# A change to a kernel

A Trainium2 kernel in raw Bass. Each change is traced through the code before it is run; then its result is given, and at the end why.

## The inputs

From the reference program:

~~~python
kernel_name = 'mk_gps_d1_gnn_r32_6e814c'
~~~

The reference program's inputs, by name, type and shape:

~~~text
x: float32 [3125, 256]
src: int32 [50000]
dst: int32 [50000]
L0_gnn_W: float32 [8, 256, 256]
L0_gnn_att_src: float32 [8, 256]
L0_gnn_att_dst: float32 [8, 256]
L0_gnn_bias_gat: float32 [8, 256]
L0_gnn_gate_weights: float32 [8]
L0_gnn_ln_gamma: float32 [256]
L0_gnn_ln_beta: float32 [256]
L0_gnn_Wo: float32 [256, 256]
L0_gnn_bo: float32 [256]
L0_mix_w_norm1: float32 [256]
L0_mix_w_qkv: float32 [256, 768]
L0_mix_w_out: float32 [256, 256]
L0_mix_b_out: float32 [256]
L0_mix_w_norm2: float32 [256]
L0_ffn_gate_w: float32 [256, 16]
L0_ffn_gate_b: float32 [16]
L0_ffn_w1: float32 [16, 256, 512]
L0_ffn_b1: float32 [16, 512]
L0_ffn_w2: float32 [16, 512, 256]
L0_ffn_b2: float32 [16, 256]
L0_ffn_gamma: float32 [256]
L0_ffn_beta: float32 [256]
~~~

## The kernel

This version passes the check below. Parts that the changes do not touch are left out, as marked.

~~~python
from contextlib import ExitStack
import concourse.bass as bass
from concourse import mybir
P = 128
N, D, H = 3125, 256, 8
KD = D // P
NT = -(-N // P)
NP = NT * P
LAST = N - (NT - 1) * P
NE = 50000
CHUNKS = -(-NE // P)
DW = P // H
WINDOWS = -(-N // DW)
STEPS = CHUNKS + WINDOWS - 1
G, HG = 16, 8
GROUPS = -(-STEPS // G)
SJ = -(-(GROUPS * G) // P)
SP_ = SJ * P
ONE, AS = D, D + 1
RW = 272
DST_PAD = 4080
# ... lines 22 to 28 stand in the diff
E, F, FK = 16, 512, 512 // P
TILES = (2 * N + E * (P - 1)) // P
SLOTS = TILES * P
PART = NP + P
# ... lines 33 to 35 left out
I32, U32 = mybir.dt.int32, mybir.dt.uint32
# ... lines 37 to 39 left out
ds = bass.ds
class Count:
    def __init__(self, sem, n=1, base=0):
        self.sem, self.n, self.base = sem, n, base
    def at(self, t, k=None):
        return self.base + t * self.n + (self.n if k is None else k)
    def again(self, tiles):
        return Count(self.sem, self.n, self.at(tiles - 1))
    def then(self, tiles, n=1):
        return Count(self.sem, n, self.at(tiles - 1))
def wait(eng, count, t, k=None):
    v = count.at(t, k)
    if not isinstance(v, int) or v > 0:
        eng.wait_ge(count.sem, v)
def pipeline(eng, n, stages, U=2, extra=2, between=None):
# ... lines 55 to 58 left out
        for lag, stage in stages:
# ... lines 60 to 70 left out
        for lag, stage in stages:
# ... lines 72 to 74 left out
def tile(T, t, lo, hi):
    return T[:, t, lo:hi] if isinstance(t, int) else T[:, ds(t, 1), lo:hi].rearrange("p t f -> p (t f)")
def col(T, t, n=1):
    return T[:, t * n:t * n + n] if isinstance(t, int) else T[:, ds(t * n, n)]
def row(T, t):
    return T[t * P:(t + 1) * P, :] if isinstance(t, int) else T[ds(t * P, P), :]
def at_row(ap):
    return bass.IndirectOffsetOnAxis(ap=ap, axis=0)
class Line:
    def __init__(self, sem):
        self.sem, self.n = sem, 0
# ... lines 86 to 88 left out
    def do(self, ins):
        ins.then_inc(self.sem, 1)
        self.n += 1
        self.eng.wait_ge(self.sem, self.n)
class Loads:
    def __init__(self, sem):
        self.sem, self.n = sem, 0
    def expect(self, n):
        self.n += n
    def wait(self, eng, but=0):
        eng.wait_ge(self.sem, 16 * (self.n - but))
def build(nc, a, out):
    with ExitStack() as top:
        def dram(name, shape, dt=F32):
            return nc.dram_tensor(name, shape, dt, kind="Internal").ap()
        def sb(name, shape, dt=F32, ctx=top):
            return ctx.enter_context(nc.sbuf_tensor(name, shape, dt))
        def ps(ctx, name, shape=(P, 512)):
            return ctx.enter_context(nc.psum_tensor(name, list(shape), F32))
        def sem(name):
            return top.enter_context(nc.semaphore(name))
        node_rows = dram("node_rows", (NP, RW))
# ... lines 111 to 124 stand in the diff
        o += 2 * E
        minus, same_head = cst[:, o:o + P], cst[:, o + P:o + 2 * P]
# ... lines 127 to 134 stand in the diff
        slot = sb("slot", [P, 2, NT], U32)
        wts = sb("wts", [P, 2, NT])
        expert_of = sb("expert_of", [1, TILES], I32)
        row_of = sb("row_of", [1, TILES], I32)
# ... lines 139 to 153 left out
        s_gate = sem("s_gate")
        edge_ctx = ExitStack()
        srcT = sb("srcT", [P, CHUNKS], U32, edge_ctx)
# ... lines 157 to 162 stand in the diff
        flag_rows = dram("flag_rows", (SP_ * H, P + 1))
        rowc = sb("rowc", [P, 2, SJ], U32, edge_ctx)
        with ExitStack() as ctx:
            C1 = CHUNKS - 1
            end_i = sb("end_i", [1, C1], I32, ctx)
            ends = sb("ends", [1, 3, C1], ctx=ctx)
            junk = sb("junk", [P, C1], ctx=ctx)
            may_go = sb("may_go", [1, CHUNKS], ctx=ctx)
# ... lines 171 to 177 stand in the diff
            sc = sb("sc", [P, 4, SJ], ctx=ctx)
            flagged = sem("flagged")
            tab = sb("tab", [P, SJ, 3, P], ctx=ctx)
            chunk_row = sb("chunk_row", [1, 2, SP_], I32, ctx)
            s_chunk_row = sem("s_chunk_row")
            end_ready, ends_ps, rows_ready, steps_in, steps_ps = sem("end_ready"), sem("ends_ps"), sem("rows_ready"), sem("steps_in"), sem("steps_ps")
# ... lines 184 to 211 left out
            pE, pW = pT[0], pT[1]
# ... lines 213 to 220 left out
            with nc.Block() as block:
                @block.sync
                def _(sp):
                    sp.dma_start(cst[:, :], a["cst"][:, :]).then_inc(consts.sem, 16)
# ... lines 225 to 234 left out
                    def store(t, c, r):
                        wait(sp, a_sb, t)
                        sp.sem_inc(s_gate, 1)
                        wait(sp, copied, t)
                        sp.sem_inc(s_gate, 1)
                        sp.dma_start(row(node_rows, t), tile(xna, t, 0, RW)).then_inc(moves.sem, 16)
                    def store_flags(t, c, r):
                        if isinstance(t, int) and 7 <= t < 7 + SJ:
                            j = t - 7
                            sp.wait_ge(flagged, 1)
                            sp.dma_start(flag_rows[j * P * H:(j + 1) * P * H, :].rearrange("(p h) e -> p h e", h=H),
                                         flags[:, j, :].unsqueeze(1).to_broadcast([P, H, P + 1])).then_inc(moves.sem, 16)
# ... lines 247 to 251 left out
                def _(pool):
# ... lines 253 to 255 left out
                    for j in range(SJ):
                        pool.indirect_dma_start(gsd[:, j, :], None, a["dst_chunk"][:, :], at_row(rowc[:, 0, j:j + 1])).then_inc(s_gsd, 16)
                    pool.wait_ge(s_gsd, 16 * SJ)
# ... lines 259 to 266 stand in the diff
                    act.dma_start(attT[:, :, :, :], a["att_T"][:, :, :, :]).then_inc(s_att, 16)
# ... lines 268 to 289 left out
                    def exps(t, c, r):
# ... lines 291 to 294 left out
                    def vs(t, c, r):
                        wait(act, kv_done, t - 2)
                        act.sem_inc(s_gate, 1)
                        for g in range(KD):
                            act.activation(vv[:, c, g, 0:P], pV[c][:, g * P:(g + 1) * P], ACT.Copy, scale=col(rr, t)).then_inc(v_sb.sem, 1)
# ... lines 300 to 306 left out
                    pipeline(act, NT, [(3, qTs), (0, copies), (1, exps), (1, vs)])
                @block.tensor
                def _(pe):
                    consts.wait(pe)
# ... lines 311 to 320 stand in the diff
                        if h % 2 == 0 and j >= 8:
# ... lines 322 to 373 left out
                def _(dve):
# ... lines 375 to 392 left out
                    dve.sem_inc(rows_ready, 1)
# ... lines 394 to 397 left out
                    line.do(dve.tensor_scalar(place_of[:, :], step_no[:, 0:2], -1.0, float(WINDOWS - 1), ALU.mult, ALU.add))
                    for j in range(2):
                        line.do(dve.tensor_scalar(junk[:, :], pW[:, 0:C1], place_of[:, j:j + 1], None, ALU.is_le, ALU.add, accum_out=cnt[:, j:j + 1]))
# ... lines 401 to 411 stand in the diff
                            dve.bn_stats(tile(st6, t, 0, 6), tile(xna, t, 0, D)).then_inc(v_stat, 1)
# ... lines 413 to 420 left out
                    dve.sem_inc(v_stat, 1)
# ... lines 422 to 427 left out
                    dve.wait_ge(v_stat, NT + 3)
# ... lines 429 to 435 stand in the diff
                        wait(dve, copied, t - 2)
                        dve.tensor_scalar(xs[:, c, :], tile(xna, t, 0, D), col(mean, t), col(rs, t), ALU.subtract, ALU.mult).then_inc(normed.sem, 1)
                    def elu(t, c, r):
                        wait(dve, elu_e, t)
                        dve.tensor_scalar(mz[:, c, :], pQ[c][:, :], col(rr, t), 0.0, ALU.mult, ALU.max).then_inc(qk_sb.sem, 1)
# ... lines 441 to 447 left out
                    def flag_turns():
# ... lines 449 to 451 left out
                    def flag_values():
                        dve.tensor_scalar(flags[:, :, :], turns[:, :, :], -BIG, None, ALU.mult).then_inc(flagged, 1)
                        line.do(dve.tensor_tensor(sc[:, 0, :], gsd[:, :, 1], cs[:, 3, :], ALU.subtract))
                    def step_codes():
# ... lines 456 to 458 left out
                    def step_joins():
# ... lines 460 to 462 left out
                    def step_planes(j):
                        def part():
                            dve.tensor_scalar(tab[:, j, 0, :], gsd[:, j, 1:P + 1], cs[:, 3, j:j + 1], None, ALU.subtract)
                            dve.tensor_scalar(tab[:, j, 1, :], ones, sc[:, 2, j:j + 1], None, ALU.mult)
                            dve.tensor_scalar(tab[:, j, 2, :], ones, sc[:, 3, j:j + 1], None, ALU.mult).then_inc(tabs, 1)
# ... lines 468 to 474 stand in the diff
                                if i == 0:
                                    line.do(dve.tensor_scalar(step_tab[:, g, G], by_step[:, j, :, G - 1], 1.0, None, ALU.add))
# ... lines 477 to 483 stand in the diff
                            parts[t - FIRST]()
                    pipeline(dve, NT, [(0, norm), (2, elu), (0, tables)], extra=FIRST + len(parts) - 2)
# ... lines 486 to 503 left out
        MW = HG * (H + 1)
        top_rows = dram("top_rows", (GROUPS * G, DW * MW + H + 1))
        with ExitStack() as ctx:
# ... lines 507 to 510 left out
            V2, V3, VA, PB = 2, 3, 2, 4
# ... lines 512 to 516 left out
            flg = sb("flg", [P, V2, P + 1], ctx=ctx)
# ... lines 518 to 520 left out
            after = sb("after", [P, P], ctx=ctx)
# ... lines 522 to 531 left out
            topd = sb("topd", [P, V2, 2, MW], ctx=ctx)
            pw = sb("pw", [P, 2, HG, P], ctx=ctx)
            acc = sb("acc", [P, VA, HG, D + 2], ctx=ctx)
            dall = sb("dall", [P, SP_], ctx=ctx)
            bg = acc[:, :, :, :].rearrange("p v s f -> p (v s f)")[:, 0:H * D].rearrange("p (h f) -> p h f", h=H)
# ... lines 537 to 543 stand in the diff
            mdT = flat[:, SP_:3 * SP_].rearrange("p (j d i h) -> p j d i h", d=DW, i=2, h=H)
# ... lines 545 to 550 left out
            mix_rows = dram("mix_rows", (NP, D))
# ... lines 552 to 555 left out
            hx = sb("hx", [P, 2, D], ctx=ctx)
            s_x2 = [sem(f"s_x2{c}") for c in range(2)]
            num_ps, on_sb, onT_ps, onT_sb, h_ps = Count(sem("num_ps")), Count(sem("on_sb"), 3), Count(sem("onT_ps")), Count(sem("onT_sb")), Count(sem("h_ps"))
            rms, mixed = Count(sem("rms")), Count(sem("mixed"))
            gam = sb("gam", [P, 2, KD], ctx=ctx)
            betaR = mix_a[:, KD * D:KD * D + KD * P].rearrange("p (k f) -> p k f", k=KD)
            v_cw, cw_ps = sem("v_cw"), sem("cw_ps")
# ... lines 563 to 569 stand in the diff
            lm_in, chain_ps, share, rs_ps = qk_sb.then(NT), a_sb.then(NT, 2), Count(sem("share"), 2), kv_done.then(NT)
            turned, p_in, tl_in = Count(sem("turned"), 2), Count(sem("p_in")), qT_ps.then(NT)
            td_in_ps, td_in = Count(sem("td_in_ps")), qT_sb.then(NT)
            pw_in, prod, acced, den_in = Count(sem("pw_in"), 2), Count(sem("prod"), G, 1 + AHEAD * G), Count(sem("acced"), G), Count(sem("den_in"))
            md_ps, md_sb = Count(sem("md_ps")), Count(sem("md_sb"))
            UPTO, CHAIN, AFTER, CARRY, TOP, LESS, SCALE, KEEP, LASTS = range(1, 10)
            def groups(stages):
                for tau in range(GROUPS + max(lag for lag, _ in stages)):
                    for lag, stage in stages:
                        if 0 <= tau - lag < GROUPS:
                            stage(tau - lag)
            def node_tile(stage):
# ... lines 582 to 589 stand in the diff
                def _(pool):
                    for j in range(SJ):
                        pool.indirect_dma_start(gad[:, j, :], None, ad_rows.rearrange("(w d) h -> w (d h)", d=DW), at_row(rowc[:, 1, j:j + 1])).then_inc(s_gad, 16)
                    def landed(k):
                        pool.wait_ge(s_rows[k % len(s_rows)], 16 * (k // len(s_rows) + 1))
                        pool.sem_inc(fetched, 1)
# ... lines 596 to 608 left out
                def _(dve):
# ... lines 610 to 659 left out
                    def top_lasts(g):
                        wait(dve, p_in, g)
                        wait(dve, td_in_ps, g - V2)
                        dve.tensor_tensor(topl[:, g % V2, :, 0:H], tl_ps.rearrange("p (s h) -> p s h", h=H), steps_of(lastT, g).unsqueeze(2).to_broadcast([P, G, H]),
                                          ALU.mult).then_inc(stat.sem, 1)
                    def spread(i):
                        def stage(g):
                            wait(dve, p_in, g)
                            wait(dve, prod, g - 1, (i + 1) * HG)
                            s = slice(i * HG, (i + 1) * HG)
                            dve.tensor_tensor(pw[:, i, :, :].rearrange("p s (d h) -> p s d h", h=H), pexp[:, g % V2, s, :].unsqueeze(2).to_broadcast([P, HG, DW, H]),
                                              eq[:, g % V3, s, :].unsqueeze(3).to_broadcast([P, HG, DW, H]), ALU.mult).then_inc(pw_in.sem, 1)
                        return stage
                    def accumulate(s):
# ... lines 674 to 680 stand in the diff
                                dve.wait_ge(acced.sem, n)
                            if s == 0:
                                wait(dve, stat, g, KEEP)
                            before = acc[:, k % VA, s % HG - 1, 0:D + 1] if s % HG else acc[:, (k - 1) % VA, HG - 1, 0:D + 1]
                            dve.scalar_tensor_tensor(out=acc[:, k % VA, s % HG, 0:D + 1], in0=before, scalar=rsc[:, g % V2, s:s + 1],
                                                     in1=pO[n % PB][:, 0:D + 1], op0=ALU.mult, op1=ALU.add).then_inc(acced.sem, 1)
# ... lines 687 to 750 left out
                def _(act):
                    def copy_as(g):
                        at = nc.values_load_multi_w_load_instructions(step_tab[0:1, g, 0:G], engines=(mybir.EngineType.Activation,), min_val=0, max_val=RING - 1,
# ... lines 754 to 756 left out
                        act.sem_inc(s_gate, 1)
                        wait(act, z_ps, g - V2)
# ... lines 759 to 764 stand in the diff
                        act.activation(eqT[:, g % V2, :, :], eq_ps.rearrange("p (i e) -> p i e", i=2), ACT.Copy).then_inc(eqT_sb.sem, 1)
                    def fifth(g):
# ... lines 767 to 769 left out
                    def last_max(g):
                        wait(act, stat, g, UPTO)
                        wait(act, chain_ps, g - V2, 1)
                        act.activation(lastm[:, g % V2, :], own_step, ACT.Copy, scale=upto[:, g % V2, P - 1:P]).then_inc(lm_in.sem, 1)
                    def shrink(g):
                        wait(act, stat, g, LESS)
# ... lines 776 to 779 left out
                    def exps(g):
# ... lines 781 to 783 left out
                    def last_flags(g):
                        wait(act, td_in_ps, g - V2)
                        act.activation(topl[:, g % V2, :, H], steps_of(lastT, g), ACT.Copy).then_inc(tl_in.sem, 1)
                    def copy_top(g):
                        wait(act, td_in_ps, g)
                        if g >= V2:
                            act.wait_ge(s_top, 16 * (g - 1))
                        act.activation(topd[:, g % V2, :, :], td_ps.rearrange("p (i c) -> p i c", i=2), ACT.Copy).then_inc(td_in.sem, 1)
                    def keep_den(i):
                        def stage(g):
                            k = 2 * g + i
                            wait(act, acced, g, (i + 1) * HG)
                            act.activation(dall[:, k * HG:(k + 1) * HG], acc[:, k % VA, :, D], ACT.Copy).then_inc(den_in.sem, 1)
                        return stage
                    @node_tile
                    def copy_on(t):
# ... lines 800 to 802 left out
                    def mean_square(t):
# ... lines 804 to 806 left out
                    @node_tile
                    def copy_h(t):
# ... lines 809 to 816 stand in the diff
                    def eq_turn(g):
# ... lines 818 to 846 left out
                    def tops(g):
# ... lines 848 to 853 left out
                    at = [None] * 4
                    def product(lo, hi):
                        def stage(g):
# ... lines 857 to 908 left out
                    wait(pe, acced, GROUPS - 1)
                    for i in (1, 0):
                        wait(pe, md_sb, 1 - i) if i == 0 else wait(pe, den_in, 2 * GROUPS - 1)
# ... lines 912 to 915 left out
                def _(sp):
# ... lines 917 to 919 left out
                    sp.dma_start(gam[:, 1, :], a["ln_beta"][:, :]).then_inc(consts.sem, 16)
# ... lines 921 to 964 stand in the diff
        x2 = sb("x2", [P, NT, D], ctx=node_ctx)
        al = sb("al", [P, 2, NT, H], ctx=node_ctx)
        with ExitStack() as ctx:
# ... lines 968 to 972 left out
            mdg = sb("mdg", [P, NT, 2, H], ctx=ctx)
# ... lines 974 to 980 stand in the diff
            tj = sb("tj", [1, 2, TILES, E], ctx=ctx)
# ... lines 982 to 989 left out
            AG = sb("AG", [P, 2, H, D], ctx=ctx)
# ... lines 991 to 1010 left out
            pA = [ps(ctx, f"pa{i}") for i in range(4)]
# ... lines 1012 to 1018 stand in the diff
            xt = sb("xt", [P, 2, D], ctx=ctx)
            hw_in = Count(sem("hw_in"))
            s_xt, x_sum = [sem(f"s_xt{c}") for c in range(2)], Count(sem("x_sum"), 4)
            picked, rank_ps, placed, pick_kept, y_moved = Count(sem("picked"), 10), Count(sem("rank_ps")), Count(sem("placed"), 5), Count(sem("pick_kept")), Count(sem("y_moved"))
            lg_ps, lg_in, xg_in, xo_in, y_kept = (Count(sem(n)) for n in ("lg_ps", "lg_in", "xg_in", "xo_in", "y_kept"))
            def norm_counts(name):
                return [Count(sem(name + "_sum")), Count(sem(name + "_mom"), 2), Count(sem(name + "_std")), Count(sem(name + "_inv")), Count(sem(name + "_out"))]
            r_sum, r_mom, r_std, r_inv, r_out = r_norm = norm_counts("res")
            y_sum, y_mom, y_std, y_inv, y_out = y_norm = norm_counts("y")
            def clear(eng, half):
                eng.wait_ge(zero_in, 1)
                eng.wait_ge(free_in, 1)
                for e in range(half, E, 3):
                    first = eng.value_load(free_row[0:1, e:e + 1], min_val=0, max_val=E * PART - P)
                    eng.dma_start(xs_rows[ds(first, P), :], zero[:, :]).then_inc(s_scat[0] if half == 2 else cleared, 16)
            with nc.Block() as block:
                @block.sync
                def _(sp):
                    sp.dma_start(wn2[:, :], a["mix_w_norm2"].partition_broadcast(P)).then_inc(consts.sem, 16)
                    sp.wait_ge(s_mdw, 32)
                    sp.dma_start(md_win.rearrange("(j p d) m -> p j (d m)", p=P, d=DW), mdw[:, :, :]).then_inc(moves.sem, 16)
                    moves.expect(1)
# ... lines 1041 to 1048 stand in the diff
                    sp.dma_start(jn[:, :], a["tile_no"][:, :]).then_inc(consts.sem, 16)
                    def store(t, c, r):
                        wait(sp, xo_in, t)
                        sp.dma_start(row(x2_rows, t), xo[:, c, :]).then_inc(s_xo[c], 16)
                    def load_x(t, c, r):
                        wait(sp, x_sum, t - 2)
# ... lines 1055 to 1061 stand in the diff
                    sp.wait_ge(cleared, 16 * (E - len(range(2, E, 3))))
                @block.gpsimd
                def _(pool):
# ... lines 1065 to 1078 stand in the diff
                        pool.tensor_tensor(xg[:, c, :], tile(xna, t, 0, D), gwb[:, :], ALU.add).then_inc(xg_in.sem, 1)
                    def with_x(t, c, r):
                        if isinstance(t, int) and t == 0:
# ... lines 1082 to 1087 left out
                        pool.sem_inc(s_gate, 1)
                        pool.tensor_tensor(tile(x2, t, 0, D), tile(x2, t, 0, D), hw[:, c, :], ALU.add).then_inc(x_sum.sem, 1)
                        wait(pool, x_sum, t, 3)
                        pool.sem_inc(s_gate, 1)
                        pool.tensor_tensor(tile(x2, t, 0, D), tile(x2, t, 0, D), xt[:, c, :], ALU.add).then_inc(x_sum.sem, 1)
                    def with_beta(t, c, r):
# ... lines 1094 to 1097 left out
                    def scatter(t, c, r):
                        wait(pool, placed, t)
                        wait(pool, y_moved, t)
# ... lines 1101 to 1107 stand in the diff
                @block.scalar
                def _(act):
# ... lines 1110 to 1133 left out
                    def root(i, counts):
                        def stage(t, c, r):
                            wait(act, counts[1], t)
                            act.activation(st[:, c, i, 7:8], st[:, c, i, 7:8], ACT.Sqrt, bias=eps[:, 0:1]).then_inc(counts[2].sem, 1)
# ... lines 1138 to 1165 left out
                def _(pe):
# ... lines 1167 to 1175 left out
                    def weigh(lo, hi):
                        def stage(t, c, r):
                            if lo == 0:
                                wait(pe, r_sum, t - 1)
                            for i in range(lo, hi):
                                wait(pe, (aT_a, aT_v)[i % 2], t, i // 2 + 1)
                                for k in range(4):
                                    n = 4 * i + k
                                    mm = pe.matmul(pW[:, 0:D], aT[:, c, n, :], W[:, n % KD, n // KD, :], start=(n == 0), stop=(n == H * KD - 1))
                            if hi == 4:
                                mm.then_inc(w_ps.sem, 1)
# ... lines 1187 to 1220 left out
                def _(dve):
                    def neighbours(lo, hi):
                        def stage(t, c, r):
                            if lo == 0:
                                dve.wait_ge(s_AG[c], (r + 1) * 16)
                                wait(dve, own_in, t)
                            for h in range(lo, hi):
                                ins = dve.scalar_tensor_tensor(out=own[:, c, h, :], in0=AG[:, c, h, :], scalar=al[:, 0, t, h:h + 1] if isinstance(t, int) else al[:, 0, ds(t, 1), h:h + 1].rearrange("p t h -> p (t h)"),
                                                               in1=own[:, c, h, :], op0=ALU.mult, op1=ALU.add)
                            if hi == H:
                                ins.then_inc(agg_in.sem, 1)
# ... lines 1232 to 1247 left out
                    def stats(i, counts):
                        def stage(t, c, r):
                            wait(dve, counts[0], t)
                            dve.sem_inc(s_gate, 1)
                            dve.bn_stats(st[:, c, i, 0:6], source(i, t, c)).then_inc(counts[1].sem, 1)
                        return stage
                    def moments(i, counts):
                        def stage(t, c, r):
                            wait(dve, counts[1], t, 1)
                            dve.sem_inc(s_gate, 1)
                            dve.bn_aggr(st[:, c, i, 6:8], st[:, c, i, 0:6]).then_inc(counts[1].sem, 1)
                        return stage
                    def inverse(i, counts):
                        def stage(t, c, r):
                            wait(dve, counts[2], t)
                            dve.reciprocal(st[:, c, i, 7:8], st[:, c, i, 7:8]).then_inc(counts[3].sem, 1)
                        return stage
                    def normalise(i, counts):
                        def stage(t, c, r):
                            wait(dve, counts[3], t)
                            if i:
                                wait(dve, yT_ps, t - 2)
                                wait(dve, y_kept, t - 2)
                            dve.tensor_scalar(yt[:, c, :] if i else res[:, c, :], source(i, t, c), st[:, c, i, 6:7], st[:, c, i, 7:8],
                                              ALU.subtract, ALU.mult).then_inc(counts[4].sem, 1)
# ... lines 1273 to 1277 left out
                    def top(i):
                        def stage(t, c, r):
# ... lines 1280 to 1301 left out
                    def place(i):
                        def stage(t, c, r):
# ... lines 1304 to 1390 left out
        with ExitStack() as ctx:
            U = 6
# ... lines 1393 to 1430 left out
            with nc.Block() as block:
                @block.sync
                def _(sp):
# ... lines 1434 to 1452 left out
                    def store(t, c, r):
                        wait(sp, o_in, t)
                        sp.dma_start(row(out, t), o[:, c % 2, :]).then_inc(s_out[c % 2], 16)
# ... lines 1456 to 1506 left out
                def _(dve):
# ... lines 1508 to 1528 left out
                    def add_expert(k):
                        def stage(t, c, r):
                            if k == 0:
                                dve.wait_ge(s_g[c], (r + 1) * 32)
                            else:
                                wait(dve, v_in, t, 1)
                            w = wts[:, k, t:t + 1] if isinstance(t, int) else wts[:, k, ds(t, 1)]
                            dve.scalar_tensor_tensor(out=v[:, c, :], in0=g[:, c, k, :], scalar=w, in1=v[:, c, :] if k else tile(y_all, t, 0, D), op0=ALU.mult, op1=ALU.add).then_inc(v_in.sem, 1)
# ... lines 1537 to 1560 left out
                def _(pool):
                    def store(j, c, r):
                        wait(pool, ye_sb, j)
                        pool.sem_inc(s_gate, 1)
                        pool.dma_start(row(ys_rows, j), ye[:, c % 2, :]).then_inc(s_ye[c % 2], 16)
# ... lines 1566 to 1568 left out
                    for t in range(NT):
                        wait(pool, v_in, t - VU)
                        for k in range(2):
                            pool.indirect_dma_start(g[:, t % VU, k, :], None, ys_rows[:, :], at_row(slot[:, k, t:t + 1])).then_inc(s_g[t % VU], 16)
        experts_ctx.close()
def constants():
# ... lines 1575 to 1588 stand in the diff
    g = {k: np.asarray(v) for k, v in inputs.items()}
    x = np.zeros((NP, D), g["x"].dtype)
# ... lines 1591 to 1618 left out
~~~

## The check

Each version is built for the chip and then run in the instruction-level simulator with its race detector on. The run must end, and the outputs must be finite and agree with the reference within bounds. A version can fail by a data race, a semaphore race, a deadlock, NaN or inf, wrong values, a read of memory that it has not written, or a refusal by the build. The simulator fills memory that was never written with NaN and refuses most reads of bytes that still belong to an earlier tile. The race detector takes semaphore waits and drains, with what follows from them, as order. Queue order serves between TensorE's matmuls and transposes, except in the row-tile case below; on another engine it does not order a compute instruction's write after an earlier compute instruction's read, whatever the distance. It also counts as data races, when nothing orders them, two engines on one PSUM bank and 32-partition quadrant, reads included; two matmuls from different row tiles of one tiling mode into one bank and quadrant; and two Pool instructions in which different Q7 cores both read or both write the same 16 partitions, the cores being counted from each operand's start partition. A wait on an engine's compute instruction covers its earlier compute instructions. Most reads of SBUF or PSUM bytes last written under another tensor's name are refused, padding included.

## Change 1, to the kernel above

~~~diff
--- before.py
+++ after.py
@@ -22,7 +22,7 @@
 RING, FLY, LEAD, AHEAD = 55, 4, 192, 2
 PARTS = 4
 HP = HG // PARTS
-TAB = 20
+TAB = 21
 BIG = 1e30
 QH = 8
 HD = D // QH
@@ -111,14 +111,12 @@
         ad_rows = dram("ad_rows", (NP, H))
         x2_rows = dram("x2_rows", (NP, D))
         xs_rows, ys_rows = dram("xs_rows", (E * PART + 2 * P, D)), dram("ys_rows", (SLOTS, D))
-        agg_rows = dram("agg_rows", (GROUPS * G, P, D))
-        cst = sb("cst", [P, 4 * P + 16 + SJ + 2 * NT + 1 + HG * H + 2 * E + 2 * P + G + 4])
-        ident, tri, ones, same_win = (cst[:, i * P:(i + 1) * P] for i in range(4))
-        o = 4 * P
+        agg_win = dram("agg_win", (NP // DW, P, D))
+        cst = sb("cst", [P, 3 * P + 16 + SJ + HG * H + 2 * E + 2 * P + G + 4 + SP_ // G])
+        ident, tri, ones = (cst[:, i * P:(i + 1) * P] for i in range(3))
+        o = 3 * P
         iota16, step_no = cst[:, o:o + 16], cst[:, o + 16:o + 16 + SJ]
         o += 16 + SJ
-        tile_win, dst_no = cst[:, o:o + 2 * NT].rearrange("p (j t) -> p j t", t=NT), cst[:, o + 2 * NT:o + 2 * NT + 1]
-        o += 2 * NT + 1
         same_step = cst[:, o:o + HG * H].rearrange("p (s h) -> p s h", h=H)
         o += HG * H
         from_end, part_row = cst[:, o:o + E], cst[:, o + E:o + 2 * E]
@@ -127,8 +125,8 @@
         o += 2 * P
         own_step, slot_code = cst[:, o:o + G], cst[:, o + G:o + G + 1]
         is_node, spare_row = cst[:, o + G + 1:o + G + 2], cst[:, o + G + 2:o + G + 4]
+        group_start = cst[0:1, cst.shape[1] - SP_ // G:cst.shape[1]]
         eps = sb("eps", [P, 3])
-        last_row = sb("last_row", [P, NT], U32)
         last_step = sb("last_step", [P, 2], U32)
         picks = sb("picks", [P, NT, REC])
         used = sb("used", [P, E])
@@ -157,6 +155,9 @@
         step_tab = sb("step_tab", [1, SP_ // G, TAB], I32, edge_ctx)
         free_at = sb("free_at", [1, CHUNKS], I32, edge_ctx)
         step_chunk = dram("step_chunk", (2, SP_), I32)
+        win_last = dram("win_last", (2, P), I32)
+        win_end = sb("win_end", [1, WINDOWS], I32, edge_ctx)
+        win_slot = sb("win_slot", [1, WINDOWS], I32, edge_ctx)
         stepT = sb("stepT", [P, 4, SP_], ctx=edge_ctx)
         dlocT, lastT, keepT, joinT = (stepT[:, i, :] for i in range(4))
         firstT = sb("firstT", [P, SP_], ctx=edge_ctx)
@@ -171,7 +172,8 @@
             cs = sb("cs", [P, 6, SJ], ctx=ctx)
             cnt = sb("cnt", [P, 2], ctx=ctx)
             place_of = sb("place_of", [P, 2], ctx=ctx)
-            by_tile = sb("by_tile", [P, 2, NT], ctx=ctx)
+            places = sb("places", [1, 2, SP_ // G], ctx=ctx)
+            halves = sb("halves", [1, 2, 2, SP_ // G], I32, ctx)
             gsd = sb("gsd", [P, SJ, P + 2], I32, ctx)
             turns = sb("turns", [P, SJ, P + 1], ctx=ctx)
             flags = sb("flags", [P, SJ, P + 1], ctx=ctx)
@@ -259,8 +261,11 @@
                     with nc.allow_non_contiguous_dma(reason="a word of each step"):
                         pool.dma_start(step_chunk[0, :].rearrange("(p j) -> p j", j=SJ), rowc[:, 0, :].bitcast(I32)).then_inc(s_chunk_row, 16)
                         pool.dma_start(step_chunk[1, :].rearrange("(p j) -> p j", j=SJ), gsd[:, :, P + 1]).then_inc(s_chunk_row, 16)
-                    pool.wait_ge(s_chunk_row, 32)
+                        pool.wait_ge(steps_in, 1)
+                        pool.dma_start(win_last.rearrange("j p -> p j"), last_step[:, :].bitcast(I32)).then_inc(s_chunk_row, 16)
+                    pool.wait_ge(s_chunk_row, 48)
                     pool.dma_start(chunk_row[:, :, :], step_chunk.rearrange("(o i) n -> o i n", o=1)).then_inc(s_chunk_row, 16)
+                    pool.dma_start(win_end[:, :], win_last.rearrange("(o j) p -> o (j p)", o=1)[:, 0:WINDOWS]).then_inc(s_chunk_row, 16)
                 @block.scalar
                 def _(act):
                     consts.wait(act)
@@ -311,10 +316,6 @@
                     pe.wait_ge(end_ready, 1)
                     pe.matmul(pE[:, 0:C1], ones[0:1, :], ends[:, 1, :], start=True, stop=True).then_inc(ends_ps, 1)
                     pe.matmul(pW[:, 0:C1], ones[0:1, :], ends[:, 0, :], start=True, stop=True).then_inc(ends_ps, 1)
-                    pe.wait_ge(steps_in, 1)
-                    for j in range(2):
-                        mm = pe.matmul(pE[:, 448:448 + NT], same_win, by_tile[:, j, :], start=(j == 0), stop=(j == 1))
-                    mm.then_inc(steps_ps, 1)
                     pe.wait_ge(s_W, 32)
                     for j in range(2 * H):
                         k, h = j // H, j % H
@@ -401,11 +402,7 @@
                     line.do(dve.tensor_tensor(cnt[:, :], cnt[:, :], place_of[:, :], ALU.add))
                     line.do(dve.tensor_scalar(cnt[:, :], cnt[:, :], float(STEPS - 1), 0.0, ALU.min, ALU.max))
                     line.do(dve.tensor_copy(last_step[:, :], cnt[:, :]))
-                    for j in range(2):
-                        line.do(dve.tensor_scalar(by_tile[:, j, :], tile_win[:, j, :], cnt[:, j:j + 1], None, ALU.mult))
                     dve.sem_inc(steps_in, 1)
-                    dve.wait_ge(steps_ps, 1)
-                    line.do(dve.tensor_scalar(last_row[:, :], pE[:, 448:448 + NT], float(DW), dst_no, ALU.mult, ALU.add))
                     for j in range(5):
                         dve.wait_ge(s_x[j], 16)
                         for t in range(5 * j, 5 * j + 5):
@@ -429,7 +426,7 @@
                     dve.wait_ge(s_wq, 48)
                     line.do(dve.tensor_reduce(gmx[:, 0:1], gw[:, :], AX.X, ALU.max))
                     dve.tensor_scalar(gmx[:, 0:1], gmx[:, 0:1], -1.0, None, ALU.mult).then_inc(v_gw, 1)
-                    dve.wait_ge(steps_ps, 2)
+                    dve.wait_ge(steps_ps, 1)
                     dve.tensor_copy(V[:, :, :].rearrange("p k (i h) -> p k h i", i=2), pq[:, 0:4 * H].rearrange("p (k h i) -> p k h i", h=H, i=2)).then_inc(v_W, 1)
                     def norm(t, c, r):
                         wait(dve, xT_ps, t - 2)
@@ -468,7 +465,7 @@
                         return part
                     def chunk_part(i, lo, hi):
                         def part():
-                            dve.wait_ge(s_chunk_row, 48)
+                            dve.wait_ge(s_chunk_row, 80)
                             by_step = chunk_row[:, i, :].rearrange("o (q s j) -> o j q s", s=G, j=SJ)
                             for j in range(lo, hi):
                                 g = slice(j * P // G, (j + 1) * P // G)
@@ -477,7 +474,21 @@
                                 else:
                                     line.do(dve.tensor_copy(step_tab[:, g, 0:G], by_step[:, j, :, :]))
                         return part
-                    parts = [flag_turns, flag_values, step_codes, step_joins, *(step_planes(j) for j in range(SJ)), chunk_part(0, 0, SJ), chunk_part(1, 0, 3), chunk_part(1, 3, SJ)]
+                    def window_ends():
+                        dve.wait_ge(s_chunk_row, 80)
+                        line.do(dve.tensor_scalar(win_slot[:, :], win_end[:, :], 2 * HG - 1, None, ALU.bitwise_and))
+                        line.do(dve.tensor_scalar(win_end[:, :], win_end[:, :], 1.0, None, ALU.add))
+                    def windows_done():
+                        by_step = chunk_row[:, 0, :].rearrange("o (q s j) -> o j q s", s=G, j=SJ)
+                        for j in range(SJ):
+                            for i in range(2):
+                                line.do(dve.tensor_scalar(places[:, i, j * P // G:(j + 1) * P // G], by_step[:, j, :, i * HG], -1.0, float(HG * i), ALU.mult, ALU.add))
+                        line.do(dve.tensor_tensor(halves[:, 1, :, :], places[:, :, :], group_start.unsqueeze(1).to_broadcast([1, 2, SP_ // G]), ALU.add))
+                        line.do(dve.tensor_scalar(halves[:, 0, :, :], halves[:, 1, :, :], 1.0, None, ALU.add))
+                        line.do(dve.tensor_scalar(halves[:, :, :, :], halves[:, :, :, :], 1, None, ALU.arith_shift_right))
+                        for i in range(2):
+                            line.do(dve.tensor_scalar(step_tab[:, :, G + 1 + 2 * i:G + 3 + 2 * i].rearrange("o g c -> o c g"), halves[:, :, i, :], 16.0, 16.0, ALU.mult, ALU.add))
+                    parts = [flag_turns, flag_values, step_codes, step_joins, *(step_planes(j) for j in range(SJ)), chunk_part(0, 0, SJ), chunk_part(1, 0, 3), chunk_part(1, 3, SJ), window_ends, windows_done]
                     FIRST = 3
                     def tables(t, c, r):
                         if isinstance(t, int) and FIRST <= t < FIRST + len(parts):
@@ -537,7 +548,7 @@
             flat = rows[:, :, :].rearrange("p r f -> p (r f)")
             mix_a, mix_b = sb("mix_a", [P, 3 * D], ctx=ctx), sb("mix_b", [P, 3 * D], ctx=ctx)
             ml = mix_a[:, 0:SJ * DW * (H + 1)].rearrange("p (j d c) -> p j d c", d=DW, c=H + 1)
-            has = sb("has", [P, SJ, DW], ctx=ctx)
+            has = mix_b[:, SP_:SP_ + SJ * DW].rearrange("p (j d) -> p j d", d=DW)
             mm_ = sb("mm", [P, SJ, P], ctx=ctx)
             resetT = mix_b[:, 0:SP_]
             mall = flat[:, 0:SP_]
@@ -563,7 +574,7 @@
             consts.expect(7)
             s_rows = [sem(f"s_rows{c}") for c in range(FLY)]
             s_flg, s_top = [sem(f"s_flg{c}") for c in range(V2)], sem("s_top")
-            s_agg = [sem(f"s_agg{c}") for c in range(VA)]
+            s_agg, acc_free = [sem(f"s_agg{c}") for c in range(2)], sem("acc_free")
             fetched, as_in = sem("fetched"), Count(sem("as_in"))
             masks, eqT_ps, eqT_sb = qkv_ps.then(NT, 2), normed.then(NT), copied.then(NT)
             z_ps, z_low, z_sb, stat = elu_e.then(NT), Count(sem("z_low")), v_sb.then(NT), Count(sem("stat"), 9)
@@ -582,8 +593,6 @@
                 return lambda t: stage(t) if t < NT else None
             def steps_of(T, g, n=1):
                 return T[:, g * G:(g + n) * G]
-            def turns_of(k):
-                return PARTS * 16 * (k // VA)
             adsd_moves = moves.n
             with nc.Block() as block:
                 @block.gpsimd
@@ -674,7 +683,7 @@
                         def stage(g):
                             k, n = 2 * g + s // HG, g * G + s
                             if s % HG == 0 and k >= VA:
-                                dve.wait_ge(s_agg[k % VA], turns_of(k))
+                                dve.wait_ge(acc_free, k - VA + 1)
                                 wait(dve, den_in, k - VA)
                             wait(dve, prod, g, s + 1)
                             if n:
@@ -759,6 +768,34 @@
                         for s in range(G):
                             ins = act.activation(asb[:, g % V2, s, :], rows[:, ds(at[s], 1), AS:AS + H].rearrange("p c h -> p (c h)"), ACT.Copy)
                         ins.then_inc(as_in.sem, 1)
+                    def release(i):
+                        def stage(g):
+                            if g == 0:
+                                return
+                            at = step_tab[0:1, g - 1, G + 3:G + 5] if i == 0 else step_tab[0:1, g, G + 1:G + 3]
+                            stored = nc.values_load_multi_w_load_instructions(at, engines=(mybir.EngineType.Activation,), min_val=16, max_val=16 * (WINDOWS + 1))[1]
+                            for c in range(2):
+                                act.wait_ge(s_agg[c], stored[c])
+                            act.sem_inc(acc_free, 1)
+                        return stage
+                    def load_flags(g):
+                        wait(act, stat, g - V2, TOP)
+                        act.dma_start(flg[:, g % V2, :], flag_rows[g * G * H:(g + 1) * G * H, :]).then_inc(s_flg[g % V2], 16)
+                    @node_tile
+                    def store_x2(t):
+                        wait(act, mixed, t)
+                        act.dma_start(row(mix_rows, t), hx[:, t % 2, :]).then_inc(s_x2[t % 2], 16)
+                    def store_top(g):
+                        wait(act, td_in, g)
+                        by_half = top_rows.rearrange("(t s) w -> t (s w)", s=HG)[2 * g:2 * g + 2, 0:P * MW]
+                        act.dma_start(by_half.rearrange("i (p c) -> p i c", c=MW), topd[:, g % V2, :, :]).then_inc(s_top, 16)
+                    tops = top_rows[:, 0:DW * MW].rearrange("n (d c) -> n d c", c=MW)[:, :, 0:H + 1]
+                    def load_tops(g):
+                        if g == GROUPS - 1:
+                            act.wait_ge(s_top, 16 * GROUPS)
+                            for j in range(SJ):
+                                n = min(P, GROUPS * G - j * P)
+                                act.dma_start(ml[0:n, j, :, :], tops[j * P:j * P + n, :, :]).then_inc(s_top, 16)
                     def copy_eq(g):
                         wait(act, eqT_ps, g)
                         wait(act, z_ps, g - V2)
@@ -809,8 +846,8 @@
                         if t >= 2:
                             act.wait_ge(s_x2[t % 2], 16 * (t // 2))
                         act.activation(hx[:, t % 2, :], pX[:, 0:D], ACT.Copy).then_inc(mixed.sem, 1)
-                    groups([(1, fifth), (1, last_flags), (1, last_max), (3, keep_den(1)), (1, mean_square), (1, copy_h), (0, copy_as), (1, shrink), (1, exps), (0, copy_eq),
-                            (2, keep_den(0)), (1, copy_top), (0, copy_on)])
+                    groups([(0, load_flags), (2, release(0)), (1, fifth), (1, last_flags), (1, last_max), (3, keep_den(1)), (2, store_top), (1, mean_square), (1, copy_h), (0, copy_as),
+                            (2, release(1)), (1, shrink), (1, exps), (1, store_x2), (0, copy_eq), (2, keep_den(0)), (1, copy_top), (0, copy_on), (2, load_tops)])
                 @block.tensor
                 def _(pe):
                     pe.sem_inc(prod.sem, 1)
@@ -921,44 +958,29 @@
                     sp.dma_start(bob[:, :], a["bo"].partition_broadcast(P)).then_inc(consts.sem, 16)
                     sp.dma_start(wo[:, :, :], a["mix_w_out"].rearrange("(k p) n -> p k n", p=P)).then_inc(consts.sem, 16)
                     sp.dma_start(mbo[:, :], a["mix_b_out"].partition_broadcast(1)).then_inc(consts.sem, 16)
-                    @node_tile
-                    def store_x2(t):
-                        wait(sp, mixed, t)
-                        sp.dma_start(row(mix_rows, t), hx[:, t % 2, :]).then_inc(s_x2[t % 2], 16)
+                    for c in range(2):
+                        sp.sem_inc(s_agg[c], 16)
                     sp.wait_ge(s_gad, 16 * SJ)
                     sp.dma_start(ad_step.rearrange("(j p) n -> p j n", p=P), gad[:, :, :]).then_inc(moves.sem, 16)
                     moves.wait(sp, 1)
                     sp.dma_start(adsd[:, :, :], ad_step.rearrange("(g s) (d h) -> (s d) g h", s=HG, h=H)).then_inc(moves.sem, 16)
-                    def load_flags(g):
-                        wait(sp, stat, g - V2, TOP)
-                        sp.dma_start(flg[:, g % V2, :], flag_rows[g * G * H:(g + 1) * G * H, :]).then_inc(s_flg[g % V2], 16)
-                    def store(i):
-                        def stage(g):
-                            k = 2 * g + i
-                            for q in range(PARTS):
-                                wait(sp, acced, g, i * HG + (q + 1) * HP)
-                                sp.dma_start(agg_rows[k * HG + q * HP:k * HG + (q + 1) * HP, :, :].rearrange("s p f -> p s f"),
-                                             acc[:, k % VA, q * HP:(q + 1) * HP, 0:D]).then_inc(s_agg[k % VA], 16)
-                        return stage
-                    def store_top(g):
-                        wait(sp, td_in, g)
-                        by_half = top_rows.rearrange("(t s) w -> t (s w)", s=HG)[2 * g:2 * g + 2, 0:P * MW]
-                        sp.dma_start(by_half.rearrange("i (p c) -> p i c", c=MW), topd[:, g % V2, :, :]).then_inc(s_top, 16)
-                    tops = top_rows[:, 0:DW * MW].rearrange("n (d c) -> n d c", c=MW)[:, :, 0:H + 1]
-                    def load_tops(g):
-                        if g == GROUPS - 1:
-                            sp.wait_ge(s_top, 16 * GROUPS)
-                            for j in range(SJ):
-                                n = min(P, GROUPS * G - j * P)
-                                sp.dma_start(ml[0:n, j, :, :], tops[j * P:j * P + n, :, :]).then_inc(s_top, 16)
-                    groups([(0, load_flags), (2, load_tops), (1, store_x2), (2, store(0)), (1, store_top), (2, store(1))])
+                    sums = acc[:, :, :, :].rearrange("p v s f -> p (v s) f")
+                    for w in range(WINDOWS - 4, -1, -4):
+                        ends = nc.values_load_multi_w_load_instructions(win_end[0:1, w:w + 4], engines=(mybir.EngineType.SP,), min_val=1, max_val=STEPS)[1]
+                        slots = nc.values_load_multi_w_load_instructions(win_slot[0:1, w:w + 4], engines=(mybir.EngineType.SP,), min_val=0, max_val=2 * HG - 1)[1]
+                        for i in range(3, -1, -1):
+                            n = WINDOWS - 1 - w - i
+                            sp.wait_ge(s_agg[n % 2], 16 * (n // 2 + 1))
+                            sp.wait_ge(acced.sem, ends[i])
+                            sp.sem_inc(s_gate, 1)
+                            sp.dma_start(agg_win[w + i, :, :], sums[:, ds(slots[i], 1), 0:D].rearrange("p c f -> p (c f)")).then_inc(s_agg[n % 2], 16)
                     for c in range(2):
                         sp.wait_ge(s_x2[c], 16 * len(range(c, NT, 2)))
                     wait(sp, md_sb, 3)
                     moves.expect(1)
                     sp.dma_start(md_rows.rearrange("(j p d) m -> p j (d m)", p=P, d=DW), mdT.rearrange("p j d i h -> p j (d i h)")).then_inc(moves.sem, 16)
-                    for c in range(VA):
-                        sp.wait_ge(s_agg[c], PARTS * 16 * len(range(c, 2 * GROUPS, VA)))
+                    for c in range(2):
+                        sp.wait_ge(s_agg[c], 16 * (WINDOWS // 2 + 1))
                     moves.wait(sp)
         edge_ctx.close()
         W = sb("W_again", [P, KD, H, D], ctx=node_ctx)
@@ -974,7 +996,6 @@
             es = sb("es", [P, 4, NT, H], ctx=ctx)
             md_win = dram("md_win", (2 * P * DW, 2 * H))
             s_mdw, al_in, al_ex, al_done, scale_in = sem("s_mdw"), sem("al_in"), sem("al_ex"), sem("al_done"), sem("scale_in")
-            lr = sb("lr", [P, 2], U32, ctx)
             T = sb("T", [P, NT, 2, E], ctx=ctx)
             sy = sb("sy", [P, NT, 2], ctx=ctx)
             ti = sb("ti", [P, E], I32, ctx)
@@ -1012,7 +1033,7 @@
             pW, pG, pX, pY = ps(ctx, "pW_"), ps(ctx, "pG_"), ps(ctx, "pX_"), ps(ctx, "pY_")
             consts.expect(4 + KD)
             s_AG, s_xo = [sem(f"s_AG{c}") for c in range(2)], [sem(f"s_xo{c}") for c in range(2)]
-            lr_in, own_in, agg_in, aT_ps = Count(sem("lr_in")), Count(sem("own_in")), Count(sem("agg_in")), Count(sem("aT_ps"), 4)
+            own_in, agg_in, aT_ps = Count(sem("own_in")), Count(sem("agg_in")), Count(sem("aT_ps"), 4)
             aT_a, aT_v, w_ps = Count(sem("aT_a"), 2), Count(sem("aT_v"), 2), Count(sem("w_ps"))
             nT_ps, nT_sb, g_ps, yT_ps, yT_sb = (Count(sem(n)) for n in ("nT_ps", "nT_sb", "g_ps", "yT_ps", "yT_sb"))
             s_scat = [sem(f"s_scat{c}") for c in range(2)]
@@ -1041,8 +1062,19 @@
                     moves.wait(sp)
                     sp.dma_start(mdg[:, :, :, :], md_win[0:NP, :].rearrange("(t p) (i h) -> p t i h", p=P, h=H)).then_inc(moves.sem, 16)
                     moves.expect(1)
+                    def load_sums(t, c, r):
+                        if isinstance(t, int) and t < 2:
+                            return
+                        sums_to(t, c)
+                    def sums_to(t, c):
+                        wait(sp, agg_in, t - 2)
+                        m = (WINDOWS * DW - (NT - 1) * P) if isinstance(t, int) and t == NT - 1 else P
+                        rows_of = row(agg_win.rearrange("w (d h) f -> (w d) (h f)", h=H), t)
+                        sp.dma_start(AG[0:m, c, :, :].rearrange("p h f -> p (h f)"), rows_of[0:m, :] if m < P else rows_of).then_inc(s_AG[c], 16)
+                    sums_to(0, 0)
                     for k in range(KD):
                         sp.dma_start(W[:, k, :, :], a["W"][:, k * P:(k + 1) * P, :].rearrange("h p d -> p h d")).then_inc(consts.sem, 16)
+                    sums_to(1, 1)
                     sp.dma_start(betb[:, :], a["ffn_beta"].partition_broadcast(P)).then_inc(consts.sem, 16)
                     sp.dma_start(gtw[:, :, :], a["ffn_gate_w"].rearrange("(k p) n -> p k n", p=P)).then_inc(consts.sem, 16)
                     sp.dma_start(gtb[:, :], a["ffn_gate_b"].partition_broadcast(P)).then_inc(consts.sem, 16)
@@ -1055,7 +1087,7 @@
                         sp.dma_start(xt[:, c, :], row(a["x"], t)).then_inc(s_xt[c], 16)
                     for c in range(NT // HX):
                         sp.dma_start(x2[:, c * HX:(c + 1) * HX, :], mix_rows[c * HX * P:(c + 1) * HX * P, :].rearrange("(t p) f -> p t f", p=P)).then_inc(s_hx[min(c, 1)], 16)
-                    pipeline(sp, NT, [(0, load_x), (7, store)])
+                    pipeline(sp, NT, [(0, load_sums), (0, load_x), (7, store)])
                     clear(sp, 0)
                     for c in range(2):
                         sp.wait_ge(s_xo[c], 16 * len(range(c, NT, 2)))
@@ -1065,14 +1097,6 @@
                     pool.memset(zero[:, :], 0.0).then_inc(zero_in, 1)
                     for j in range(2):
                         pool.indirect_dma_start(mdw[:, j, :], None, md_rows.rearrange("(s d) m -> s (d m)", d=DW), at_row(last_step[:, j:j + 1])).then_inc(s_mdw, 16)
-                    def gather(t, c, r):
-                        wait(pool, agg_in, t - 2)
-                        pool.sem_inc(s_gate, 1)
-                        pool.tensor_copy(lr[:, c:c + 1], col(last_row, t)).then_inc(lr_in.sem, 1)
-                        wait(pool, lr_in, t)
-                        pool.sem_inc(s_gate, 1)
-                        pool.indirect_dma_start(AG[:, c, :, :].rearrange("p h f -> p (h f)"), None,
-                                                agg_rows.rearrange("s (d h) f -> (s d) (h f)", h=H), at_row(lr[:, c:c + 1])).then_inc(s_AG[c], 16)
                     def with_bias(t, c, r):
                         wait(pool, r_sum, t - 2)
                         pool.sem_inc(s_gate, 1)
@@ -1101,7 +1125,7 @@
                         pool.sem_inc(s_gate, 1)
                         for k in range(2):
                             pool.indirect_dma_start(xs_rows[:, :], at_row(slot_x[:, c, k:k + 1]), ysc[:, c, :], None).then_inc(s_scat[c], 16)
-                    pipeline(pool, NT, [(0, gather), (2, with_x), (3, with_bias), (6, with_beta), (8, scatter)])
+                    pipeline(pool, NT, [(2, with_x), (3, with_bias), (6, with_beta), (8, scatter)])
                     clear(pool, 2)
                     for c in range(2):
                         pool.wait_ge(s_scat[c], 32 * len(range(c, NT, 2)) + (1 - c) * 16 * len(range(2, E, 3)))
@@ -1575,14 +1599,12 @@
     import numpy as np
     p = np.arange(P)
     same_step = (p[:, None] // DW == np.arange(HG)[None, :]).repeat(H, axis=1)
-    same_window = p[:, None] % (P // DW) == p[None, :] // DW
-    window_in_tile = (np.arange(2)[None, :, None] * P + p[:, None, None]) // (P // DW) == np.arange(NT)[None, None, :]
-    window_in_tile = window_in_tile.reshape(P, 2 * NT)
-    parts = [np.eye(P), p[:, None] < p[None, :], np.ones((P, P)), same_window, np.tile(np.arange(16), (P, 1)),
-             p[:, None] + P * np.arange(SJ)[None, :], window_in_tile, (p % DW)[:, None], same_step,
+    parts = [np.eye(P), p[:, None] < p[None, :], np.ones((P, P)), np.tile(np.arange(16), (P, 1)),
+             p[:, None] + P * np.arange(SJ)[None, :], same_step,
              np.tile(E - np.arange(E), (P, 1)), np.tile(PART * np.arange(E), (P, 1)),
              -np.eye(P), p[:, None] % H == p[None, :] % H, p[:, None] // H == np.arange(G)[None, :], (p // H + 1 + 2 * DW)[:, None],
              (p < LAST)[:, None], np.where(p[:, None] < LAST, 0, E * PART + p[:, None] + P * np.arange(2)[None, :])]
+    parts.append(np.tile(G * np.arange(SP_ // G), (P, 1)))
     return np.concatenate([np.asarray(x, np.float32) for x in parts], axis=1)
 def lay_out(inputs):
     import numpy as np
~~~

### Trace

1. The diff, hunk by hunk.
   - `TAB` goes from 20 to 21, widening `step_tab`.
   - `agg_rows` (per step) becomes `agg_win` (per window). `cst` loses three constants and gains `group_start`; `last_row` goes.
   - New: `win_last`, `win_end`, `win_slot`, `places`, `halves`. `by_tile` goes.
   - Pool writes `last_step` to DRAM and reads it back, with `s_chunk_row` now reaching 80.
   - The `by_tile` matmuls go, so the `steps_ps` wait falls from 2 to 1.
   - `window_ends` and `windows_done` are new parts of the DVE tables.
   - `has` becomes a slice of `mix_b`.
   - `s_agg` now counts windows, and `acc_free` is new. `accumulate` waits on `acc_free`.
   - ACT gets `release`, `load_flags`, `store_x2`, `store_top` and `load_tops`. SP stores one slot per window.
   - In the node phase, `AG` is loaded by plain SP DMAs instead of Pool gathers.
   - `constants()` is matched to the new layout.

2. Constants: do width and order agree? N=3125, DW=16, WINDOWS=196, CHUNKS=391, STEPS=586, GROUPS=37, SJ=5, SP_=640, so the last part has 40 columns. The list is 3P, 16, SJ, 64, 32, 2P, G, 1, 1, 2, 40, which equals the declared width. `group_start` takes the last 40 columns of partition 0, valued 0, 16, 32 and so on.

3. `s_chunk_row`: two DMAs give 32, `win_last` gives 48, Pool waits for 48, then two reads give 80. Both DVE readers wait for 80, the full total, so no partial sum can satisfy them. The `win_last` DMA follows `pool.wait_ge(steps_in, 1)`, and `steps_in` follows `line.do(dve.tensor_copy(last_step...` with its own wait. No step of DVE printed before that increment needs this DMA.

4. `steps_ps`: the removed matmul gave one increment and the remaining producer gives the other, so the wait for 1 fits the removal. Bank `pE` columns 448 onward lose writer and reader together.

5. Window order. `place_of` is 195 minus n, so window 195 ends first. SP runs `w` from 192 to 0 and `i` from 3 to 0, visiting windows 195, 194, ..., 0 with n = 0, 1, ..., 195. The ends ascend in that order.
   - `win_end` is last step + 1, within 1..586, matching `acced.sem`, which counts one per step.
   - `win_slot` is step & 15, which is `(k % 2) * 8 + s % 8`, the slot that `accumulate` writes.
   - The `win_slot` operation reads `win_end` before the in-place add, and `line.do` separates them.

6. `windows_done`: step = p + 128j and the DRAM order is (p j), so `by_step[:, j, :, i*HG]` is the chunk at step 16(8j+q)+8i. Minus chunk, plus 8i, plus 16g gives the window advances before that step, called m. `halves` gives (m+1)>>1 and m>>1, the numbers of even and odd stores among the first m. Times 16 plus 16 adds the initial `sp.sem_inc(s_agg[c], 16)`. Columns 17,18 and 19,20 fit TAB=21, and column 16 stays as before. The values are small integers, exact in fp32, and the shift has integer operands.

7. `release` against `accumulate`. k=2 needs `acc_free` 1: `release(0)(1)` reads group 0 columns 19,20, for step 8, so all windows ending in steps 0..7 are stored. k=3 needs 2: `release(1)(1)` reads group 1 columns 17,18, for step 16. k=73 needs 72, and groups 1..36 give 72. Overwriting acc therefore follows completed DMA reads.

8. Can `s_agg` be met by mixed increments? SP waits `16 * (n // 2 + 1)` before store n: n=0 needs 16 (the initial increment), n=2 needs 32, n=195 needs 16*98. One DMA per semaphore is in flight, so each multiple of 16 means landed data, as the Trainium skill's DMA page requires. The end wait is 16*99, which is 16 plus 98 stores.

9. Does ACT deadlock? At tau, `release(0)(tau-2)` needs steps below 16(tau-2)-8; `keep_den(0)(tau-3)`, run at tau-1, already waited for them. `release(1)(tau-2)` needs group tau-3 whole, which `keep_den(1)(tau-3)` waits for earlier in the same tau. `keep_den(0)(tau-2)` comes after `release(0)(tau-2)`. DVE's stage order is left out, so whether `last_max(tau-1)` waits on something behind `accumulate(8)(tau-2)` cannot be read; no printed line closes a cycle.

10. DMAs moved to ACT. `load_flags(tau)` waits for stat TOP of tau-2, and `shrink(tau-2)` already waited for the later LESS. `store_top(g)` at lag 2 follows `copy_top(g)` at lag 1 and waits `td_in`. `store_x2` follows `copy_h` at the same lag and waits `mixed`. `load_tops` follows the last `store_top`, both at tau 38. ACT is an HWDGE issuer, so the engine is legal.

11. Does `copy_top` wait on `s_top` safely? `16 * (g - 1)` can be reached while store g-1 is also in flight, and the skill says HWDGE completion is not FIFO. The set of stores possibly in flight, g-2 and g-1, is the same as with SP issuing. The change adds no increment able to meet that wait, so it brings no new ambiguity, though the printed lines do not prove the old one harmless.

12. `has` covers `mix_b` 640..719 of 768, disjoint from `resetT` 0..639. Its writer and the earlier `mix_b` users are left out. ACT issues `load_tops` after `store_x2` has waited for the last `mixed`, so a writer that waits for those tops follows the mixing tiles.

13. `AG`: `sums_to(0, 0)` and `(1, 1)` give `agg_in` targets -1 and 0, which `wait` skips. Later t wait `agg_in` t-2. Each t adds 16 to `s_AG[c]`, matching `(r + 1) * 16`. SP at tau needs `agg_in(tau-2)` and `xo_in(tau-7)`, both older than the tile being loaded.

14. Last tile: 196*16 - 3072 = 64, so rows 0..63 of t=24 are read, all in windows 192..195, which are written. Partitions 64..127 of `AG` keep t=22's finite rows. Could t=24 be a register value and so read unwritten windows 196..199? That would bring NaN. The body of `pipeline` is left out, so whether lag 0 at t=24 is an integer cannot be read. The branch on `t == NT - 1` is written for an integer there.

15. Space and semaphores: `win_end` and `win_slot` add 784 bytes each; `cst` gives back 556 and `has` 320. Growth is small. `acc_free` replaces `lr_in` in number.

16. Weighing: the counts, slots and waits agree from first to last trip. The riskiest new access is the SP read of `acc` by register slot, closed by `sp.wait_ge(acced.sem, ends[i])` before it and `dve.wait_ge(acc_free, k - VA + 1)` after it. What remains is the unseen loop split at t=24 and the unseen DVE order. The forecast is a pass.

Verdict before the run: it passes the check (chance of passing: 70 in 100).

### Result

The version failed with a semaphore race.

~~~text
SemaphoreRace: Activation (I-12028) waits for semaphore $160 s_top >= 16, which can be met by Activation (I-11547) (incremented it to 16) and also by Activation (I-11794) (incremented it to 32): on hardware the wait may pass after either.
~~~

## Trying a fix

Activation I-12028 is the wait of `copy_top(2)`: `16 * (g - 1)` is 16. I-11547 and I-11794 are `store_top(0)` and `store_top(1)`, the increments to 16 and 32. The new ACT list puts `(2, store_top)` ahead of `(1, copy_top)`, so at tau 3 store 1 is issued just before that wait. Its increment is ordered neither after the wait nor after store 0's increment. Step 11 saw both stores in flight but let it pass. A repair must order each store's increment after the previous one's; a wait in `store_top` does so. Splitting `s_top` by parity would also serve, but left-out lines likely wait on its total. The other printed moved counters, `s_flg` and `s_x2`, alternate semaphores, and `s_agg` stores wait for their predecessor.

~~~diff
--- before.py
+++ after.py
@@ -788,4 +788,6 @@
                     def store_top(g):
                         wait(act, td_in, g)
+                        if g:
+                            act.wait_ge(s_top, 16 * g)
                         by_half = top_rows.rearrange("(t s) w -> t (s w)", s=HG)[2 * g:2 * g + 2, 0:P * MW]
                         act.dma_start(by_half.rearrange("i (p c) -> p i c", c=MW), topd[:, g % V2, :, :]).then_inc(s_top, 16)
~~~

Store g is issued only after `s_top` reaches 16 * g, which needs exactly stores 0 to g-1, all issued earlier on ACT. Thus the increment that `copy_top` does not count follows those it counts. The new wait rests only on ACT's own issued DMAs, so it closes no cycle, and totals and space stay unchanged. The risk is a second fault, such as stage order around `release` or the last tile's split, hidden until now. Chance of passing: 77 in 100.

The patched version produced NaN or inf.

~~~text
NonfiniteError: agg_win has 131072 nan elements, 50%
~~~

### A second try, on top of the first

The `s_top` race no longer shows; the first patch stands, and another fault now shows. `agg_win` has NP // DW = 200 windows, but the stores write only WINDOWS = 196. Windows 196 to 199 hold 4 * 128 * 256 = 131072 elements, exactly half of the 128 * 2048 that one tile load reads. So the load of t = 24 took all its rows: `isinstance(t, int)` was false and `m` stayed P. The loop of `pipeline` likely gives lag 0 a register there, the case left open in step 14. The change's row load set this off. A repair must make the four padding windows finite before that load. Zero stores on SP do so whichever form t takes, without touching the left-out loop. `s_agg[0]`, complete and idle by then, counts them.

~~~diff
--- before.py
+++ after.py
@@ -1078,4 +1078,8 @@
                         sp.dma_start(W[:, k, :, :], a["W"][:, k * P:(k + 1) * P, :].rearrange("h p d -> p h d")).then_inc(consts.sem, 16)
                     sums_to(1, 1)
+                    sp.wait_ge(zero_in, 1)
+                    for w in range(WINDOWS, NP // DW):
+                        sp.dma_start(agg_win[w, :, :], zero[:, :]).then_inc(s_agg[0], 16)
+                    sp.wait_ge(s_agg[0], 16 * (WINDOWS // 2 + 1 + NP // DW - WINDOWS))
                     sp.dma_start(betb[:, :], a["ffn_beta"].partition_broadcast(P)).then_inc(consts.sem, 16)
                     sp.dma_start(gtw[:, :, :], a["ffn_gate_w"].rearrange("(k p) n -> p k n", p=P)).then_inc(consts.sem, 16)
~~~

Four zero stores fill windows 196 to 199, and the wait for 16 * 103 is the full total: 99 units were already awaited, plus four. Pool's memset opens its stream, so `zero_in` closes no cycle, and `zero` has the shape of one window. No space or semaphore is added. Padding nodes now aggregate zeros, which should stay finite. The remaining risk is a later fault in the node phase or in values, not yet reached. Chance of passing: 82 in 100.

The patched version passed the check.

The passing run confirms both patches together, though not on a chip. They cure both faults: top stores no longer overlap one another, and SP waits for four zero stores. `copy_top`'s own wait on `s_top` is now redundant and could go. "A repair must order each store's increment" and "must make the four padding windows finite" are too strong: a parity split, or an integer t = 24, would serve. The loop form of `pipeline` stayed a guess.

## Why change 1 failed

The rule comes from the Trainium skill's DMA page: two transfers in flight on one semaphore can together reach a count before the first lands, so a chip could overwrite `topd` while it is being read. Before, SP issued `load_flags` between consecutive top stores; a wait for those flags here also covers the top store that SP issued before them, which likely protected `copy_top` in the check. The end of a later load that runs on fewer DMA engines does not show that an earlier store has landed, so that cover is not a general one.

The second rule: a load may cover only written DRAM, whichever form its index takes. The branch on an integer t does not shorten a load whose t is a register value. The old gather took its rows from `last_row`, clipped to real steps, so padding nodes read written rows.

The trace in hindsight. Step 11 reached the exact wait and dismissed it: "The set of stores possibly in flight, g-2 and g-1, is the same as with SP issuing", so "it brings no new ambiguity". It already cited that HWDGE completion is not FIFO, then closed on the comparison with the earlier version, whose safety it admitted the printed lines do not prove. The assumption left unchecked was that moving the stage kept its order against the other DMAs.

The printed lists show otherwise: `(1, store_top)` on SP became `(2, store_top)` on ACT, so `load_flags(2)` moved from after store 0 to before it. The rule that step 8 applied correctly to `s_agg` would have caught the wait.

Step 10 checked that `store_top` follows `copy_top` and waits `td_in`, but never its increments against the next `copy_top`. Step 16's "counts, slots and waits agree" was therefore false for `s_top`.

Step 14 asked the right question and closed too early: that the branch on `t == NT - 1` is written for an integer shows intent, not that t=24 is one. DVE's `extra=FIRST + len(parts) - 2` beside a largest lag of 2 suggests that the unrolled head is the largest lag plus `extra`. For SP's node pipeline that is 9 by default, which would leave 16 tiles to a loop with U=2 and make t=24 a register value. The body of `pipeline` is left out, so that split is inferred, but the second run shows a load of the whole tile. Step 14 also named the result, NaN from windows 196 to 199, and the patched version fills them with zeros.

To carry over. When DMA stages move to another queue or lag, list for each wait on their shared semaphore the transfers already issued but not known complete, and check which other waits, such as one on a later load of the old queue, had ordered them for the check; a wait on the transfers' own full count orders them on a chip too. Two in flight on one semaphore make a partial-count wait ambiguous. Where a loop may hand a stage a register index, check the last tile in that form too.
